# A change to a kernel

A Trainium2 kernel in raw Bass for eight cores. Each change is traced through the code before it is run; then its result is given, and at the end why.

## The inputs

From the reference program:

~~~python
kernel_name = 'mk_seq_postln_d1_jaxref_1024_e19dae'
def setup_inputs(seed: int = 0):
    np.random.seed(seed)
    _w = jnp.asarray
    def _L0_attn_setup():
        import jax, jax.numpy as jnp
        import numpy as np
        B, T, D, H = (4, 8192, 1024, 16)
        EPS = 1e-05
        key = jax.random.key(seed)
        ks = jax.random.split(key, 10)
        s = 1.0 / np.sqrt(D)
        return {'x': jax.random.normal(ks[0], (B, T, D), jnp.float32), 'Wq': jax.random.normal(ks[1], (D, D), jnp.float32) * s, 'bq': jax.random.normal(ks[2], (D,), jnp.float32) * 0.01, 'Wk': jax.random.normal(ks[3], (D, D), jnp.float32) * s, 'bk': jax.random.normal(ks[4], (D,), jnp.float32) * 0.01, 'Wv': jax.random.normal(ks[5], (D, D), jnp.float32) * s, 'bv': jax.random.normal(ks[6], (D,), jnp.float32) * 0.01, 'Wh': jax.random.normal(ks[7], (D, D), jnp.float32) * s, 'bh': jax.random.normal(ks[8], (D,), jnp.float32) * 0.01, 'gamma': jnp.ones((D,), jnp.float32), 'beta': jnp.zeros((D,), jnp.float32)}
    _L0_attn_in = _L0_attn_setup()
    def _L0_ffn_setup():
        import jax, jax.numpy as jnp
        import numpy as np
        EPS = 1e-05
        def _quantize(W):
            gamma = jnp.mean(jnp.abs(W))
            return jnp.clip(jnp.round(W / (gamma + EPS)), -1.0, 1.0)
        key = jax.random.key(seed)
        k_x, k_w1, k_b1, k_w2, k_b2 = jax.random.split(key, 5)
        n_embd = 1024
        d_ff = 4 * n_embd
        B, S = (4, 4096)
        bound1 = 1.0 / np.sqrt(n_embd)
        bound2 = 1.0 / np.sqrt(d_ff)
        x = jax.random.normal(k_x, (B, S, n_embd), dtype=jnp.float32)
        W1 = jax.random.uniform(k_w1, (d_ff, n_embd), jnp.float32, -bound1, bound1)
        b1 = jax.random.uniform(k_b1, (d_ff,), jnp.float32, -bound1, bound1)
        W2 = jax.random.uniform(k_w2, (n_embd, d_ff), jnp.float32, -bound2, bound2)
        b2 = jax.random.uniform(k_b2, (n_embd,), jnp.float32, -bound2, bound2)
        return {'x': x, 'W1': W1, 'b1': b1, 'W2': W2, 'b2': b2}
    _L0_ffn_in = _L0_ffn_setup()
    _d = {
        "L0_attn_x": _L0_attn_in["x"],
        "L0_attn_Wq": _L0_attn_in["Wq"],
        "L0_attn_bq": _L0_attn_in["bq"],
        "L0_attn_Wk": _L0_attn_in["Wk"],
        "L0_attn_bk": _L0_attn_in["bk"],
        "L0_attn_Wv": _L0_attn_in["Wv"],
        "L0_attn_bv": _L0_attn_in["bv"],
        "L0_attn_Wh": _L0_attn_in["Wh"],
        "L0_attn_bh": _L0_attn_in["bh"],
        "L0_attn_gamma": _L0_attn_in["gamma"],
        "L0_attn_beta": _L0_attn_in["beta"],
        "L0_ffn_W1": _L0_ffn_in["W1"],
        "L0_ffn_b1": _L0_ffn_in["b1"],
        "L0_ffn_W2": _L0_ffn_in["W2"],
        "L0_ffn_b2": _L0_ffn_in["b2"],
    }
    _x0 = _d["L0_attn_x"]
    _d["L0_attn_x"] = jax.random.normal(jax.random.fold_in(jax.random.key(seed), 1), (32, 2048, 1024), dtype=_x0.dtype)
    del _x0
    return _d
~~~

## The kernel

This version passes the check below. Parts that the changes do not touch are left out, as marked.

~~~python
import contextlib
import numpy as np
import concourse.bass as bass
import concourse.mybir as mybir
from concourse.bass_utils import run_bass_kernel_spmd
F32 = mybir.dt.float32
BF16 = mybir.dt.bfloat16
F16 = mybir.dt.float16
F8 = mybir.dt.float8e4
AF = mybir.ActivationFunctionType
ALU = mybir.AluOpType
AX = mybir.AxisListType
P = 128
# ... lines 14 to 18 left out
FCN = FF // P
EPS = 1e-5
NG = 16
XS = 256.0
# ... lines 23 to 27 left out
def build_nc(B, T):
    TPB = T // P
    NT = B * TPB
    NP = NT // 2
    PPB = TPB // 2
    NSUP = NT // 4
    GPP = 2 * FCN // NP
    assert T % 512 == 0 and 2 * FCN == GPP * NP
    nc = bass.Bass("TRN2", target_bir_lowering=False)
    x_d = nc.dram_tensor("x", [B, T, D], F32, kind="ExternalInput").ap()
# ... lines 38 to 44 left out
    out_d = nc.dram_tensor("out", [B, T, D], F32, kind="ExternalOutput").ap()
    x2_d = nc.dram_tensor("x2scr", [B, T, D], F32, kind="Internal").ap()
    aform_d = nc.dram_tensor("aform", [NP, P, XFW], F16, kind="Internal").ap()
    xform_d = nc.dram_tensor("xform", [NT // 2, P, XFW], F16, kind="Internal").ap()
    a_d = nc.dram_tensor("ascr", [B, P, 2048], BF16, kind="Internal").ap()
# ... lines 50 to 57 left out
    with contextlib.ExitStack() as es:
        def place(at, tensors):
            made = []
            for name, shape, dt, size in tensors:
                made.append(nc.alloc_sbuf_tensor_at(name, [P] + shape, dt, offset=at))
                at += (size + 63) // 64 * 64
            assert at <= nc.sbuf_usable_end, at - nc.sbuf_usable_end
            return made, at
        base = (nc.sbuf_base + 63) // 64 * 64
        (id32, ones32, ones16, b1c, sm, st_r, st_b, st_e, bnst, mv, gcol, bt, gc, m6, m6r, sel), base = place(
            base, [
# ... lines 69 to 72 left out
                ("bt", [DC, 2], F32, 64), ("gc", [DC], F32, 32), ("m6", [6], F32, 24), ("m6r", [6], F32, 24),
                ("sel", [8], F32, 32)])
        (WF, aXT, BROW, HR, KB0, KB1, KB2, VB0, VB1, VB2, aT), abase = place(base, [
            ("WF", [2, 7, 2, 4, 512], BF16, 114688), ("aXT", [56, P], F16, 14336), ("BROW", [2, 1024], BF16, 4096),
            ("HR", [1024], BF16, 2048)] + [(f"KB{i}", [1024], F32, 4096) for i in range(3)]
            + [(f"VB{i}", [1024], F32, 4096) for i in range(3)] + [("aT", [512], F32, 2048)])
        KB, VB = (KB0, KB1, KB2), (VB0, VB1, VB2)
        (aSTG, XA, XB, EK0, EK1, V160, V161, AST, GW), _ = place(abase, [
            ("aSTG", [14, 512], F16, 14336), ("XA", [1024], F32, 4096), ("XB", [1024], F32, 4096),
            ("EK0", [2048], BF16, 4096), ("EK1", [2048], BF16, 4096), ("V160", [2048], BF16, 4096),
# ... lines 83 to 89 stand in the diff
            + [(f"XR{i}", [1024], F32, 4096) for i in range(4)] + [("hc16", [6, NT], BF16, 12 * NT)])
        A_sb, Q16, QT, XR = (A0, A1), (Q160, Q161), (QT0, QT1), (XR0, XR1, XR2, XR3)
        (BR,), _ = place(abase - 2048 - 4096 * 4, [("BR", [1024], F32, 4096)])
        (R16,), _ = place(abase - 2048 - 4096, [("R16", [2, 1024], BF16, 4096)])
        (W1F, W2Q, HST, RING, XT, STG, XN0, XN1, RES0, RES1, SNAP, HC, T1B, b2b), _ = place(base, [
            ("W1F", [7, 4, 2048], F8, 57344), ("W2Q", [FCN, 1024], F8, 32768),
            ("HST", [NG, 2, 2, 256], BF16, 32768), ("RING", [NR, 2, 2, 256], BF16, NR * 2048),
# ... lines 97 to 101 left out
        XN, RES = (XN0, XN1), (RES0, RES1)
        qbase = base + 57344 + 32768
        (QL0, QL1, QL2, QL3, QLT, QA21), _ = place(qbase, [
# ... lines 105 to 107 left out
        def sem(name):
            return es.enter_context(nc.semaphore(name))
        P_K = es.enter_context(nc.psum_tensor("P_K", [P, 1024], F32))
        P_V = es.enter_context(nc.psum_tensor("P_V", [P, 1024], F32))
        P_A = es.enter_context(nc.psum_tensor("P_A", [P, 512], F32))
        P_SP = es.enter_context(nc.psum_tensor("P_SP", [P, 512], F32))
        P_T = es.enter_context(nc.psum_tensor("P_T", [P, 1024], F32))
# ... lines 115 to 117 left out
        P_O = (P_K, P_V)
        X_P, Y_P, Z_P = (P_A, P_SP), P_T[:, 0:512], P_T[:, 512:1024]
        d_c0, d_c1, d_c2, d_b1 = sem("d_c0"), sem("d_c1"), sem("d_c2"), sem("d_b1")
        d_xa, d_xb, d_gw, d_br = sem("d_xa"), sem("d_xb"), sem("d_gw"), sem("d_br")
        d_wl = (sem("d_wl0"), sem("d_wl1"))
        d_aform, d_axt = sem("d_aform"), (sem("d_axt0"), sem("d_axt1"), sem("d_axt2"))
        d_ast, d_ald = sem("d_ast"), (sem("d_ald0"), sem("d_ald1"))
        d_xr = (sem("d_xr0"), sem("d_xr1"), sem("d_xr2"), sem("d_xr3"))
        d_qst, d_qt = (sem("d_qst0"), sem("d_qst1")), (sem("d_qt0"), sem("d_qt1"))
        d_x2st = (sem("d_x2st0"), sem("d_x2st1"), sem("d_x2st2"), sem("d_x2st3"))
        d_out = (sem("d_out0"), sem("d_out1"))
        v_const, pe_br, v_brow = sem("v_const"), sem("pe_br"), sem("v_brow")
        s_ws, v_wcomb, s_whi, v_wf = sem("s_ws"), sem("v_wcomb"), sem("s_whi"), sem("v_wf")
        v_var, s_std, v_stat, s_xh = sem("v_var"), sem("s_std"), sem("v_stat"), sem("s_xh")
        v_acomb, s_ahi, v_alo = sem("v_acomb"), sem("s_ahi"), sem("v_alo")
        pe_2, pe_5, pe_7 = ((sem("pe_2a"), sem("pe_2b")), (sem("pe_5a"), sem("pe_5b")), (sem("pe_7a"), sem("pe_7b")))
        pe_3, pe_4 = (sem("pe_3a"), sem("pe_3b")), (sem("pe_4a"), sem("pe_4b"))
        pe_1, pe_6 = (sem("pe_1a"), sem("pe_1b")), (sem("pe_6a"), sem("pe_6b"))
        s_n1, s_n2, s_n3 = ((sem("s_n1a"), sem("s_n1b")), (sem("s_n2a"), sem("s_n2b")), (sem("s_n3a"), sem("s_n3b")))
        v_q11, v_q22 = (sem("v_q11a"), sem("v_q11b")), (sem("v_q22a"), sem("v_q22b"))
        v_q12, s_c21 = (sem("v_q12a"), sem("v_q12b")), (sem("s_c21a"), sem("s_c21b"))
        v_sub, s_exp, s_ehi, v_elo = sem("v_sub"), sem("s_exp"), sem("s_ehi"), sem("v_elo")
        v_vp, s_vhi, v_vlo, pe_a, v_asb = sem("v_vp"), sem("s_vhi"), sem("v_vlo"), sem("pe_a"), sem("v_asb")
        v_qn, pe_y, v_z0, v_zy = sem("v_qn"), sem("pe_y"), sem("v_z0"), sem("v_zy")
        v_var2, s_std2, v_fin, s_x2 = sem("v_var2"), sem("s_std2"), sem("v_fin"), sem("s_x2")
        s_gabs, v_gs, v_hc = sem("s_gabs"), sem("v_gs"), sem("v_hc")
        pe_gt, v_q, d_b2 = sem("pe_gt"), sem("v_q"), sem("d_b2")
        d_q = (sem("d_q0"), sem("d_q1"), sem("d_q2"), sem("d_q3"))
        d_xn, d_form, d_xt = (sem("d_xn0"), sem("d_xn1")), sem("d_form"), (sem("d_xt0"), sem("d_xt1"))
        v_comb, s_fhi, v_flo = sem("v_comb"), sem("s_fhi"), sem("v_flo")
        pe_p1, pe_p2, pe_p6, pe_p5, pe_p7, pe_p3, pe_p4 = (sem("pe_p1"), sem("pe_p2"), sem("pe_p6"), sem("pe_p5"),
                                                           sem("pe_p7"), sem("pe_p3"), sem("pe_p4"))
# ... lines 150 to 156 stand in the diff
        def c_sum(u): return sm[:, 48 + 16 * u:64 + 16 * u]
        def c_rcp(u): return sm[:, 80 + 16 * u:96 + 16 * u]
        GT0 = 112
        c128 = sm[:, 144:146]
        negc = sm[:, 146:148]
        epsc = sm[:, 151:152]
        SEL = ((sel[0:2, 0:1], sel[0:2, 1:2]), (sel[0:6, 2:3], sel[0:6, 3:4]))
# ... lines 164 to 171 left out
        F_P1, F_P2, F_P3, F_P4, F_P5, F_P6, F_P7 = range(7)
        FORMS = (F_P5, F_P1, F_P6, F_P7, F_P3, F_P2, F_P4)
        FPOS = {F_P1: 0, F_P2: 1, F_P6: 2, F_P5: 3, F_P7: 4, F_P3: 5, F_P4: 6}
        XGRP = ((0, 2), (2, 5), (5, 7))
        def tile_of(s, hi, sub):
            return 4 * s + 2 * sub + hi
# ... lines 178 to 184 left out
        def sync_program(sp):
            sp.dma_start(out=id32[:], in_=ident_d).then_inc(d_c0, 16)
            sp.dma_start(out=gc[:, :], in_=w_d["gamma"].rearrange("(c p) -> p c", p=P),
# ... lines 188 to 195 left out
            def aforms_in(n, grp):
# ... lines 197 to 199 left out
                if n >= 1:
                    sp.wait_ge((pe_2, pe_7, pe_3)[grp][1], n)
# ... lines 202 to 244 left out
            def forms_in(s):
                for u in range(2):
                    sp.wait_ge(d_form, 16 * (2 * s + u + 1))
                    if u == 0 and s >= 1:
                        sp.wait_ge(pe_p4, NG * s)
# ... lines 250 to 254 left out
            for s in range(NSUP):
                if s + 1 < NSUP:
                    tokens_in(2 * s + 2)
                forms_in(s)
                if s + 1 < NSUP:
                    forms_out(2 * s + 2)
                    tokens_in(2 * s + 3)
                    forms_out(2 * s + 3)
        def gpsimd_program(g):
            def x_in(q):
                if q >= 1:
                    g.wait_ge(v_alo, 7 * q)
                g.dma_start(out=XA[:, :], in_=rows(x_d, 2 * q)).then_inc(d_xa, 16)
                g.dma_start(out=XB[:, :], in_=rows(x_d, 2 * q + 1)).then_inc(d_xb, 16)
# ... lines 269 to 275 stand in the diff
            def bias_in(w):
                if w >= 1:
                    g.wait_ge(pe_br, 4 * w)
                g.dma_start(out=BR[0:1, :], in_=w_d[BIAS[w]].unsqueeze(0)).then_inc(d_br, 16)
            x_in(0)
            bias_in(0)
            for i in range(8):
                w_in(i)
                if i == 5:
                    bias_in(1)
# ... lines 286 to 304 stand in the diff
            for i in range(8, 16):
                w_in(i)
                if i == 13:
                    bias_in(3)
            def a_in(b):
                if b >= 2:
                    g.wait_ge(pe_y, TPB * (b - 1))
                g.dma_start(out=A_sb[b % 2][:, :, :].rearrange("p a b -> p (a b)"),
                            in_=a_d[b]).then_inc(d_ald[b % 2], 16)
# ... lines 314 to 317 left out
            g.wait_ge(d_ast, 16 * B)
            for b in range(min(2, B)):
                a_in(b)
            for p in range(NP + 2):
                if p >= 2 and (p - 2) % PPB == 0 and p - 2 >= PPB and (p - 2) // PPB + 1 < B:
                    a_in((p - 2) // PPB + 1)
                if 1 <= p <= NP:
                    for u in range(2):
                        m = 2 * (p - 1) + u
                        if m == 0:
                            g.wait_ge(v_wf, 7 * 16)
                        if m >= 4:
                            g.wait_ge(d_x2st[m % 4], 16 * (m // 4))
                        g.dma_start(out=XR[m % 4][:, :], in_=rows(x_d, tile_no(p - 1, u))).then_inc(d_xr[m % 4], 16)
                if p >= 2:
                    x2_out(p - 2, 0)
                if 1 <= p <= NP:
                    for u in range(2):
                        g.wait_ge(v_elo, 2 * (NP + p - 1) + u + 1)
                        g.dma_start(out=q_d[2 * (p - 1) + u], in_=Q16[u][:, :]).then_inc(d_qst[u], 16)
# ... lines 338 to 341 left out
            for e in range(NT):
                s, hi, sub = e // 4, (e // 2) % 2, e % 2
                if e >= 2:
                    g.wait_ge(d_out[e % 2], 16 * (e // 2))
                g.dma_start(out=RES[e % 2][:, :], in_=rows(x2_d, tile_of(s, hi, sub))).then_inc(d_res[e % 2], 16)
                g.wait_ge(d_res[e % 2], 16 * (e // 2 + 1))
                g.tensor_tensor(out=RES[e % 2][:, :], in0=RES[e % 2][:, :], in1=b2b[:, :],
                                op=ALU.add).then_inc(g_b2, 1)
                if e >= 1:
                    s1, hi1, sub1 = (e - 1) // 4, ((e - 1) // 2) % 2, (e - 1) % 2
                    g.wait_ge(v_o, e)
                    g.dma_start(out=rows(out_d, tile_of(s1, hi1, sub1)),
                                in_=RES[(e - 1) % 2][:, :]).then_inc(d_out[(e - 1) % 2], 16)
            g.wait_ge(v_o, NT)
            g.dma_start(out=rows(out_d, NT - 1), in_=RES[(NT - 1) % 2][:, :]).then_inc(d_out[(NT - 1) % 2], 16)
            g.wait_ge(d_out[0], 16 * (NT // 2))
            g.wait_ge(d_out[1], 16 * (NT // 2))
        def vector_program(v):
# ... lines 360 to 362 left out
            v.memset(AST[:], 0.0)
# ... lines 364 to 400 left out
            def aforms(q):
# ... lines 402 to 416 left out
                aform_lo(q, 5, F_P6, xal)
                v.drain()
                aform_lo(q, 6, F_P3, xah)
            def wform_lo(i, k, f, src):
                v.wait_ge(s_whi, 7 * i + k + 1)
                s, kc = (i // 4) % 2, i % 4
# ... lines 423 to 434 stand in the diff
                wform_lo(i, 0, F_P7, aT[:, :])
                v.drain()
                wform_lo(i, 1, F_P5, b12)
                wform_lo(i, 2, F_P1, b11)
                v.drain()
                v.tensor_tensor(out=b11, in0=b22, in1=b12, op=ALU.subtract).then_inc(v_wcomb, 1)
# ... lines 441 to 443 left out
                wform_lo(i, 4, F_P3, b22)
# ... lines 445 to 448 left out
            def bias_rows(w):
                rows_, out = ((2, BROW[0:2, w % 2, :]) if w < 3 else (6, HR[0:6, :]))
                sel_hi, sel_lo = SEL[0 if w < 3 else 1]
                v.wait_ge(pe_br, 4 * (w + 1))
# ... lines 453 to 470 left out
            def c12(s, n):
                dst = buf((KB, VB)[s], n, 1)[:, 512:1024]
                v.wait_ge(s_n2[s], n + 1)
                v.wait_ge(pe_3[s], n + 1)
# ... lines 475 to 499 left out
            def sm_elo(n, u):
                v.wait_ge(s_ehi, 2 * n + u + 1)
                v.tensor_tensor(out=EK[u][:, 1024:2048], in0=buf(KB, n, u)[:, :], in1=EK[u][:, 0:1024],
                                op=ALU.subtract).then_inc(v_elo, 1)
            def sm_vlo(n, u):
                v.wait_ge(s_vhi, 2 * n + u + 1)
                v.tensor_tensor(out=V16[u][:, 1024:2048], in0=buf(VB, n, u)[:, :], in1=V16[u][:, 0:1024],
                                op=ALU.subtract).then_inc(v_vlo, 1)
            def copy_A(b):
                v.wait_ge(pe_a, (b + 1) * TPB)
                if b >= 1:
                    v.wait_ge(d_ast, 16 * b)
                for lo in range(2):
                    for e in range(2):
                        hp = e * 64
                        src = P_T[hp:hp + 64, 0:512].rearrange("p (c w) -> p c w", w=64)
                        dst = [AST[hp:hp + 64, i, :].rearrange("p (c w) -> p c w", w=128)[:, :, hp:hp + 64]
# ... lines 517 to 519 left out
                        else:
                            ins = v.scalar_tensor_tensor(out=dst[1], in0=src, scalar=1.0 / XS, in1=dst[0],
                                                         op0=ALU.mult, op1=ALU.subtract)
                    v.drain()
                ins.then_inc(v_asb, 1)
# ... lines 525 to 537 left out
            for p in range(NP + 1):
                live, prev, ahead = p < NP, p >= 1, p + 2 < NP
                if p >= 2 and (p - 1) % PPB == 0:
                    copy_A((p - 1) // PPB - 1)
# ... lines 542 to 576 left out
            copy_A(B - 1)
# ... lines 578 to 601 left out
            def sm_qlo(p, u):
# ... lines 603 to 608 left out
                v.engine_nop().then_inc(v_elo, 1)
# ... lines 610 to 673 left out
            for w in range(2):
                ins = v.reduce_sum(out=sm[:, GT0 + w:GT0 + w + 1], in_=gcol[:, w * FCN:(w + 1) * FCN], axis=AX.X)
            ins.then_inc(v_gs, 1)
# ... lines 677 to 690 left out
            for k in range(4):
                a11, a12, a22 = W1F[:, F_P1, k, :], W1F[:, F_P2, k, :], W1F[:, F_P4, k, :]
                s4, s1, s2, s3 = W1F[:, F_P3, k, :], W1F[:, F_P5, k, :], W1F[:, F_P6, k, :], W1F[:, F_P7, k, :]
# ... lines 694 to 704 left out
            for n in range(16, 32):
                c = 2 * (n - 16)
                ternary(n, 1, W2Q[:, c:c + 2, :].rearrange("p c d -> p (c d)"))
            v.drain()
            xa, xb = XN0, XN1
            def form_src(f):
                return {F_P5: T1B[:, :], F_P1: xa[:, 0:512], F_P6: xa[:, 0:512], F_P7: xb[:, 0:512],
                        F_P3: xb[:, 512:1024], F_P2: xa[:, 512:1024], F_P4: xa[:, 512:1024]}[f]
# ... lines 713 to 734 left out
            def make_form(n, k):
                if k >= 1:
                    form_lo(n, k - 1)
                elif n >= 1:
                    v.wait_ge(d_form, 16 * n)
                if k < 7:
                    combine(n, k)
# ... lines 742 to 748 stand in the diff
                if hi == 0 and sub == 1:
                    v.wait_ge(pe_ring, NG * (s + 1))
                else:
                    v.wait_ge(pe_end, 3 * s + 1 + hi * (1 + sub))
                v.tensor_tensor(out=r[:, :], in0=r[:, :], in1=P_O[sub][:, :], op=ALU.add).then_inc(v_r2, 1)
                v.drain()
                for q in range(2):
# ... lines 756 to 761 stand in the diff
                v.scalar_tensor_tensor(out=mv[:, e % 2, 4:5], in0=mv[:, e % 2, 0:1], scalar=-1.0,
                                       in1=mv[:, e % 2, 3:4], op0=ALU.mult, op1=ALU.mult)
                v.drain()
                v.tensor_scalar(out=r[:, :], in0=r[:, :], scalar1=mv[:, e % 2, 3:4], scalar2=mv[:, e % 2, 4:5],
                                op0=ALU.mult, op1=ALU.add).then_inc(v_o, 1)
            for s in range(NSUP):
                for g in range(NG):
                    n = s * NG + g
                    hc = HC[:, n % 2, :, :]
                    v.wait_ge(pe_p2, n + 1)
                    v.wait_ge(s_1, n + 1)
                    v.tensor_tensor(out=hc[:, 0, :], in0=Y_P[:, 0:256], in1=SNAP[:, 0, :],
# ... lines 774 to 779 stand in the diff
                                    op=ALU.add).then_inc(v_c22, 1)
                    v.wait_ge(pe_p3, n + 1)
                    v.tensor_tensor(out=hc[:, 1, :], in0=Z_P[:, 0:256], in1=SNAP[:, 1, :],
                                    op=ALU.add).then_inc(v_c12, 1)
                    ring = RING[:, n % NR, :, :, :]
                    v.wait_ge(s_h22, n + 1)
                    v.wait_ge(s_h21, n + 1)
                    v.wait_ge(s_h1, n + 1)
                    if n >= NR:
                        v.wait_ge(pe_ring, n - NR + 1)
                    v.tensor_copy(out=ring[:, 0, :, :], in_=hc[:, 0:4:2, :])
                    v.drain()
# ... lines 792 to 804 stand in the diff
                a.activation(out=mv[:, :, 2], in_=mv[:, :, 1], func=AF.Sqrt, bias=epsc, scale=1.0).then_inc(s_std, 1)
            def xhat(q):
                a.wait_ge(v_stat, q + 1)
                a.activation(out=XA[:, :], in_=XA[:, :], func=AF.Identity, bias=st_b[:, 2 * q:2 * q + 1],
                             scale=st_r[:, 2 * q:2 * q + 1])
                a.activation(out=XB[:, :], in_=XB[:, :], func=AF.Identity, bias=st_b[:, 2 * q + 1:2 * q + 2],
                             scale=st_r[:, 2 * q + 1:2 * q + 2]).then_inc(s_xh, 1)
            def aform_hi(q, ks):
                xal, xah, xbl, xbh = XA[:, 0:512], XA[:, 512:1024], XB[:, 0:512], XB[:, 512:1024]
                for k in ks:
                    f, src, sums = ((F_P5, aT[:, :], 1), (F_P1, xal, 1), (F_P7, xbl, 2), (F_P2, xah, 2),
                                    (F_P4, xbh, 2), (F_P6, xal, 3), (F_P3, xah, 4))[k]
                    a.wait_ge(v_acomb, 4 * q + sums)
# ... lines 818 to 837 stand in the diff
                elif n < NP:
                    a.wait_ge(v_vlo, 2 * n + u + 1)
                else:
                    a.wait_ge(v_z0, 2 * (n - NP) + u + 1)
            def keep1(s, n):
                a.wait_ge(pe_1[s], n + 1)
                if n >= 2:
                    taken(s, n - 2, 1)
                a.copy(out=buf((KB, VB)[s], n, 1)[:, 0:512], in_=BX[s]).then_inc(s_n1[s], 1)
            def keep2(s, n):
                a.wait_ge(pe_6[s], n + 1)
                a.copy(out=buf((KB, VB)[s], n, 1)[:, 512:1024], in_=BX[s]).then_inc(s_n2[s], 1)
            def keep3(s, n):
# ... lines 851 to 853 left out
                a.copy(out=(KB, VB)[s][2][:, 512:1024], in_=BX[s]).then_inc(s_n3[s], 1)
            def c21(s, n):
                a.wait_ge(pe_4[s], n + 1)
                a.copy(out=(KB, VB)[s][2][:, 0:512], in_=BX[s]).then_inc(s_c21[s], 1)
            def exp(n, u):
                kb = buf(KB, n, u)
                a.wait_ge(v_sub, 2 * n + u + 1)
                a.activation(out=kb[:, :], in_=kb[:, :], func=AF.Exp, scale=1.0 / XS).then_inc(s_exp, 1)
                a.drain()
            def ek_hi(n, u):
                if n >= 1:
                    a.wait_ge(pe_a, 2 * (n - 1) + u + 1)
                a.copy(out=EK[u][:, 0:1024], in_=buf(KB, n, u)[:, :]).then_inc(s_ehi, 1)
            def v_hi(n, u):
                a.wait_ge(v_vp, 2 * n + u + 1)
                a.copy(out=V16[u][:, 0:1024], in_=buf(VB, n, u)[:, :]).then_inc(s_vhi, 1)
            def gabs(t):
                a.wait_ge(d_gw, 16 * (t + 1))
                a.activation(out=GW[:, :], in_=GW[:, :], func=AF.Abs, accum_out=gcol[:, t:t + 1]).then_inc(s_gabs, 1)
            a.wait_ge(v_const, 1)
            a.wait_ge(d_c1, 16)
# ... lines 875 to 891 stand in the diff
                if live:
                    keep1(1, p)
                if prev:
                    ek_hi(p - 1, 0)
                if live:
                    keep2(0, p)
                if prev:
                    v_hi(p - 1, 0)
                if ahead:
# ... lines 901 to 906 stand in the diff
                    keep3(0, p)
                if ahead:
                    xhat(p + 2)
                if live:
                    keep3(1, p)
                if prev:
# ... lines 913 to 916 left out
                if ahead:
                    aform_hi(p + 2, range(3))
                if live:
                    c21(1, p)
                if ahead:
                    aform_hi(p + 2, range(3, 7))
# ... lines 923 to 930 stand in the diff
                    a.wait_ge(d_qst[u], 16 * p)
                a.copy(out=Q16[u][:, 0:1024], in_=buf(KB, NP + p, u)[:, :]).then_inc(s_ehi, 1)
            def sqrt2(p, u):
                t = tile_no(p, u)
                a.wait_ge(v_var2, 2 * p + u + 1)
                a.activation(out=mv[:, u, 2:3], in_=mv[:, u, 1:2], func=AF.Sqrt, bias=st_e[:, t:t + 1],
                             scale=1.0).then_inc(s_std2, 1)
            def x2(p, u):
                m = 2 * p + u
                a.wait_ge(v_fin, m + 1)
                a.activation(out=XR[m % 4][:, :], in_=XR[m % 4][:, :], func=AF.Identity, bias=mv[:, u, 4:5],
                             scale=mv[:, u, 3:4]).then_inc(s_x2, 1)
# ... lines 943 to 975 left out
            def form_hi(n, k):
                f = FORMS[k]
                src = {F_P5: T1B[:, :], F_P1: XN0[:, 0:512], F_P6: XN0[:, 0:512], F_P7: XN1[:, 0:512],
                       F_P3: XN1[:, 512:1024], F_P2: XN0[:, 512:1024], F_P4: XN0[:, 512:1024]}[f]
# ... lines 980 to 982 left out
                a.activation(out=STG[:, 2 * f, :], in_=src, func=AF.Copy, scale=XS).then_inc(s_fhi, 1)
            def sqrt3(e):
                a.wait_ge(v_var3, e + 1)
                a.activation(out=mv[:, e % 2, 2:3], in_=mv[:, e % 2, 1:2], func=AF.Sqrt, bias=epsc,
                             scale=1.0).then_inc(s_std3, 1)
# ... lines 988 to 991 left out
            for s in range(NSUP):
                for g in range(NG):
                    n = s * NG + g
# ... lines 995 to 997 left out
                    if n >= 1:
                        a.wait_ge(v_c11, n)
                    a.copy(out=SNAP[:, 0, :], in_=xp[:, 0:256]).then_inc(s_1, 1)
                    a.wait_ge(pe_p6, n + 1)
                    if n >= 1:
                        a.wait_ge(v_c12, n)
# ... lines 1004 to 1009 stand in the diff
                    a.activation(out=hc[:, 3, :], in_=hc[:, 3, :], func=AF.Relu, bias=b1c[:, NG + g:NG + g + 1],
                                 scale=1.0 / XS).then_inc(s_h22, 1)
                    a.wait_ge(pe_p4, n + 1)
                    if n >= 2:
                        a.wait_ge(v_ring, n - 1)
                    a.activation(out=hc[:, 2, :], in_=xp[:, 0:256], func=AF.Relu, bias=b1c[:, NG + g:NG + g + 1],
                                 scale=1.0 / XS).then_inc(s_h21, 1)
# ... lines 1017 to 1023 stand in the diff
                w, kc = i // 4, i % 4
                m = 2 if w < 3 else 6
                pe.wait_ge(d_wl[i % 2], 32 * (i // 2 + 1))
                if kc == 0 and w >= 1:
                    pe.wait_ge(v_brow, w)
                    if w == 2:
                        pe.wait_ge(v_asb, B)
                for c in range(2):
                    for nh in range(2):
                        ins = pe.matmul(out=P_T[0:m, nh * 512:(nh + 1) * 512],
                                        lhsT=bt[:, kc + 4 * c, :] if w < 3 else m6[:, :],
                                        rhs=WL[i % 2][:, c, nh * 512:(nh + 1) * 512],
                                        start=kc == 0 and c == 0, stop=False, skip_group_check=True)
                if kc == 3:
                    pe.wait_ge(d_br, 16 * (w + 1))
                    for nh in range(2):
                        ins = pe.matmul(out=P_T[0:m, nh * 512:(nh + 1) * 512],
                                        lhsT=ones32[0:1, 0:2] if w < 3 else m6r[0:1, :],
                                        rhs=BR[0:1, nh * 512:(nh + 1) * 512], start=False, stop=True,
                                        skip_group_check=True)
                ins.then_inc(pe_br, 1)
            def bias(s, half, bank, start):
                pe.matmul(out=bank, lhsT=ones16[0:2, 0:128], rhs=BROW[0:2, s, half * 512:(half + 1) * 512],
                          start=start, stop=False, skip_group_check=True)
            def product(s, f, bank, start, stop):
                for kc in range(4):
                    for xp, wp in ((0, 0), (1, 0), (0, 1)):
                        ins = pe.matmul(out=bank, lhsT=aXT[:, (2 * FPOS[f] + xp) * 4 + kc, :],
                                        rhs=WF[:, s, f, wp, kc, :], start=start and kc == 0 and (xp, wp) == (0, 0),
                                        stop=stop and kc == 3 and wp == 1, skip_group_check=True)
                return ins
            def outer_A(p, u):
                m = 2 * p + u
                first, last = p % PPB == 0 and u == 0, p % PPB == PPB - 1 and u == 1
                pe.wait_ge(v_elo, m + 1)
                pe.wait_ge(v_vlo, m + 1)
                if first and p >= 1:
                    pe.wait_ge(v_asb, p // PPB)
                for h in range(H):
                    hp = (h % 2) * 64
                    for pi, (lo, ro) in enumerate(((0, 0), (1024, 0), (0, 1024))):
                        ins = pe.matmul(out=P_T[hp:hp + 64, (h // 2) * 64:(h // 2) * 64 + 64],
# ... lines 1066 to 1069 left out
                                        tile_position=(0, hp), skip_group_check=True)
                ins.then_inc(pe_a, 1)
            def q_times_A(p, u):
                m = 2 * p + u
                b = p // PPB
# ... lines 1075 to 1078 left out
                for nh in range(2):
                    pe.matmul(out=P_T[:, nh * 512:(nh + 1) * 512], lhsT=QT[u][:, 16, :],
                              rhs=HR[:, nh * 512:(nh + 1) * 512], start=True, stop=False, skip_group_check=True)
                for c in range(DC):
                    for lo, ro in ((0, 0), (1, 0), (0, 1)):
                        ins = pe.matmul(out=P_T[:, c * 128:(c + 1) * 128], lhsT=QT[u][:, 8 * lo + c, :],
                                        rhs=A_sb[b % 2][:, ro, c * 128:c * 128 + 128],
                                        start=False, stop=c % 4 == 3 and ro == 1, skip_group_check=True)
                ins.then_inc(pe_y, 1)
# ... lines 1088 to 1090 left out
            for n in range(2 * NP):
# ... lines 1092 to 1099 left out
                for s in range(2):
                    biased = not (plain and s == 1)
                    if p == 0:
                        pe.wait_ge(v_wf, 28 * (2 * ps + s + 1))
# ... lines 1104 to 1138 left out
                for s in range(2):
                    pe.wait_ge(v_q22[s], n + 1)
                    product(s, F_P3, BZ[s], False, True).then_inc(pe_3[s], 1)
# ... lines 1142 to 1149 left out
            def product(f, g, out, start, stop, done):
                for kc in range(4):
                    for part in range(2):
                        ins = pe.matmul(out=out[:, 0:256], lhsT=W1F[:, f, kc, g * 128:(g + 1) * 128],
                                        rhs=XT[:, (2 * f + part) * 4 + kc, :],
                                        start=start and kc == 0 and part == 0,
                                        stop=stop and kc == 3 and part == 1, skip_group_check=True)
                ins.then_inc(done, 1)
            def second_lo(s, g, frm, to):
                n = s * NG + g
# ... lines 1160 to 1167 stand in the diff
                                    rhs=W2Q[:, g + NG * ft, nh * 512:(nh + 1) * 512],
                                    start=g == 0 and ft == 0 and part == 0,
                                    stop=g == NG - 1 and ft == 1 and part == 1, skip_group_check=True)
                    if m == 7 and g == NG - 1:
# ... lines 1172 to 1192 stand in the diff
                    pe.wait_ge(d_xt[u], 16 * (s + 1))
                for g in range(NG):
                    n = s * NG + g
                    xp = X_P[n % 2]
                    if n >= 2:
                        pe.wait_ge(s_h21, n - 1)
                    product(F_P1, g, xp, True, False, pe_p1)
# ... lines 1200 to 1226 stand in the diff
                sync_program(h)
            @block.gpsimd
            def _(h):
                gpsimd_program(h)
            @block.vector
            def _(h):
                vector_program(h)
            @block.scalar
            def _(h):
                scalar_program(h)
            @block.tensor
            def _(h):
# ... lines 1239 to 1269 left out
~~~

## The check

Each version is built for the chip and then run in the instruction-level simulator with its race detector on. The run must end, and the outputs must be finite and agree with the reference within bounds. A version can fail by a data race, a semaphore race, a deadlock, NaN or inf, wrong values, a read of memory that it has not written, or a refusal by the build. The simulator fills memory that was never written with NaN and refuses most reads of bytes that still belong to an earlier tile.

## Change 1, to the kernel above

~~~diff
--- before.py
+++ after.py
@@ -83,7 +83,9 @@
             ("V161", [2048], BF16, 4096), ("AST", [2, 1024], BF16, 4096), ("GW", [1024], F32, 4096)])
         EK, V16 = (EK0, EK1), (V160, V161)
         (WL0, WL1), _ = place(abase + 14336 + 8192, [("WL0", [2, 1024], F32, 8192), ("WL1", [2, 1024], F32, 8192)])
-        WL = (WL0, WL1)
+        (WS0,), _ = place(abase - 2048 - 4096 * 6, [("WS0", [2, 1024], F32, 8192)])
+        (WS1,), _ = place(abase - 2048 - 4096 * 3, [("WS1", [2, 1024], F32, 8192)])
+        WL, WS = (WL0, WL1), (WS0, WS1)
         (A0, A1, Q160, Q161, QT0, QT1, XR0, XR1, XR2, XR3, hc16), _ = place(abase, [
             ("A0", [2, 1024], BF16, 4096), ("A1", [2, 1024], BF16, 4096), ("Q160", [QW], BF16, 2 * QW),
             ("Q161", [QW], BF16, 2 * QW), ("QT0", [QW // P, P], BF16, 2 * QW), ("QT1", [QW // P, P], BF16, 2 * QW)]
@@ -150,7 +152,7 @@
         s_1, s_2, s_3, s_h1, s_h21, s_h22 = (sem("s_1"), sem("s_2"), sem("s_3"), sem("s_h1"), sem("s_h21"),
                                              sem("s_h22"))
         v_c11, v_c22, v_c12, v_ring, v_store = sem("v_c11"), sem("v_c22"), sem("v_c12"), sem("v_ring"), sem("v_store")
-        pe_ring, pe_end = sem("pe_ring"), sem("pe_end")
+        pe_ring, pe_end, pe_most = sem("pe_ring"), sem("pe_end"), sem("pe_most")
         d_res, g_b2 = (sem("d_res0"), sem("d_res1")), sem("g_b2")
         v_r2, v_var3, s_std3, v_o = sem("v_r2"), sem("v_var3"), sem("s_std3"), sem("v_o")
         def c_max(u): return sm[:, 16 + 16 * u:32 + 16 * u]
@@ -269,7 +271,8 @@
             def w_in(i):
                 w, kc = i // 4, i % 4
                 if i >= 2:
-                    g.wait_ge(v_wf, 7 * (i - 1))
+                    g.wait_ge(s_ws, i - 1)
+                    g.wait_ge(pe_br, i - 1)
                 for c in range(2):
                     g.dma_start(out=WL[i % 2][:, c, :],
                                 in_=w_d[WNAMES[w]][(kc + 4 * c) * P:(kc + 4 * c + 1) * P, :]).then_inc(d_wl[i % 2], 16)
@@ -286,19 +289,17 @@
             if NP > 1:
                 x_in(1)
             for p in range(NP):
-                if p + 2 < NP:
-                    x_in(p + 2)
-                if p >= 2 and (p - 1) % PPB == 0:
-                    b = (p - 1) // PPB - 1
-                    g.wait_ge(v_asb, b + 1)
-                    g.dma_start(out=a_d[b], in_=AST[:, :, :].rearrange("p a b -> p (a b)")).then_inc(d_ast, 16)
                 for t in range(GPP * p, GPP * (p + 1)):
                     if t >= 1:
                         g.wait_ge(s_gabs, t)
                     tile = w1_tile(t) if t < FCN else w2_tile(t - FCN)
                     g.dma_start(out=GW[:, :], in_=tile).then_inc(d_gw, 16)
-            if PPB * B > 1 and (NP - 1) % PPB == 0:
-                pass
+                    if t == GPP * p and p + 2 < NP:
+                        x_in(p + 2)
+                    if t == GPP * p and p >= 2 and (p - 1) % PPB == 0:
+                        b = (p - 1) // PPB - 1
+                        g.wait_ge(v_asb, b + 1)
+                        g.dma_start(out=a_d[b], in_=AST[:, :, :].rearrange("p a b -> p (a b)")).then_inc(d_ast, 16)
             g.wait_ge(v_asb, B)
             g.dma_start(out=a_d[B - 1], in_=AST[:, :, :].rearrange("p a b -> p (a b)")).then_inc(d_ast, 16)
             bias_in(2)
@@ -423,12 +424,9 @@
                 v.tensor_tensor(out=WF[:, s, f, 1, kc, :], in0=src, in1=WF[:, s, f, 0, kc, :],
                                 op=ALU.subtract).then_inc(v_wf, 1)
             def wforms(i):
-                w = WL[i % 2]
+                w = WS[i % 2]
                 b11, b12, b21, b22 = w[:, 0, 0:512], w[:, 0, 512:1024], w[:, 1, 0:512], w[:, 1, 512:1024]
-                if i < 12:
-                    v.wait_ge(s_ws, i + 1)
-                else:
-                    v.wait_ge(pe_br, i + 1)
+                v.wait_ge(s_ws, i + 1)
                 v.tensor_tensor(out=aT[:, :], in0=b22, in1=b12, op=ALU.subtract).then_inc(v_wcomb, 1)
                 v.drain()
                 v.tensor_tensor(out=b12, in0=b12, in1=b11, op=ALU.subtract).then_inc(v_wcomb, 1)
@@ -742,7 +740,7 @@
             for n in range(2):
                 for k in range(8):
                     make_form(n, k)
-            def finish(e):
+            def finish_sum(e):
                 s, hi, sub = e // 4, (e // 2) % 2, e % 2
                 r = RES[e % 2]
                 v.wait_ge(g_b2, e + 1)
@@ -756,6 +754,8 @@
                     v.bn_stats(out=bnst[:, e % 2, 6 * q:6 * q + 6], in_=r[:, q * 512:(q + 1) * 512])
                 v.drain()
                 v.bn_aggr(out=mv[:, e % 2, 0:2], in_=bnst[:, e % 2, :]).then_inc(v_var3, 1)
+            def finish_norm(e):
+                r = RES[e % 2]
                 v.wait_ge(s_std3, e + 1)
                 v.reciprocal(out=mv[:, e % 2, 3:4], in_=mv[:, e % 2, 2:3])
                 v.drain()
@@ -774,6 +774,8 @@
                                     op=ALU.add).then_inc(v_c11, 1)
                     if s + 1 < NSUP:
                         make_form(2 * s + 2 + g // 8, g % 8)
+                    if g == 2 and s >= 1:
+                        finish_norm(4 * s - 1)
                     v.wait_ge(pe_p7, n + 1)
                     v.wait_ge(s_3, n + 1)
                     v.tensor_tensor(out=hc[:, 3, :], in0=Z_P[:, 0:256], in1=SNAP[:, 2, :],
@@ -792,13 +794,18 @@
                     v.tensor_tensor(out=ring[:, 1, :, :], in0=hc[:, 0:4:2, :], in1=ring[:, 0, :, :],
                                     op=ALU.subtract).then_inc(v_ring, 1)
                     if g == 0 and s >= 1:
+                        v.wait_ge(pe_most, s)
+                    if g == 12 and s >= 1:
                         v.wait_ge(pe_end, 3 * s)
                     v.tensor_copy(out=HST[:, g, 0, :, :], in_=hc[:, 1:4:2, :])
                     v.drain()
                     v.tensor_tensor(out=HST[:, g, 1, :, :], in0=hc[:, 1:4:2, :], in1=HST[:, g, 0, :, :],
                                     op=ALU.subtract).then_inc(v_store, 1)
-                for e in range(4 * s, 4 * s + 4):
-                    finish(e)
+                    if g == 1 and s >= 1:
+                        finish_sum(4 * s - 1)
+                for e in range(4 * s, 4 * s + (4 if s == NSUP - 1 else 3)):
+                    finish_sum(e)
+                    finish_norm(e)
         def scalar_program(a):
             def sqrt1(q):
                 a.wait_ge(v_var, q + 1)
@@ -818,20 +825,33 @@
                     if k == 0 and q >= 1:
                         a.wait_ge(d_aform, 16 * q)
                     a.copy(out=aSTG[:, 2 * FPOS[f], :], in_=src).then_inc(s_ahi, 1)
-            def wforms_hi(i):
-                w, s, kc = WL[i % 2], (i // 4) % 2, i % 4
-                if i < 12:
-                    a.wait_ge(pe_br, i + 1)
-                    a.activation(out=w[:, 0, :], in_=w[:, 0, :], func=AF.Identity, scale=gc[:, kc:kc + 1])
-                    a.activation(out=w[:, 1, :], in_=w[:, 1, :], func=AF.Identity,
-                                 scale=gc[:, kc + 4:kc + 5]).then_inc(s_ws, 1)
+            def wscale(i):
+                kc = i % 4
+                a.wait_ge(d_wl[i % 2], 32 * (i // 2 + 1))
+                if i == 8:
+                    a.wait_ge(v_elo, 2 * NP)
+                    a.wait_ge(v_vlo, 2 * NP)
+                for c in range(2):
+                    if i < 12:
+                        ins = a.activation(out=WS[i % 2][:, c, :], in_=WL[i % 2][:, c, :], func=AF.Identity,
+                                           scale=gc[:, kc + 4 * c:kc + 4 * c + 1])
+                    else:
+                        ins = a.copy(out=WS[i % 2][:, c, :], in_=WL[i % 2][:, c, :])
+                ins.then_inc(s_ws, 1)
+            def wforms_hi(i, more):
+                w, s, kc = WS[i % 2], (i // 4) % 2, i % 4
                 if i == 8 or i == 12:
                     a.wait_ge(pe_4[s], NP)
+                    a.wait_ge(pe_3[s], NP)
                 b11, b12, b21, b22 = w[:, 0, 0:512], w[:, 0, 512:1024], w[:, 1, 0:512], w[:, 1, 512:1024]
                 for f, src, sums in ((F_P7, aT[:, :], 1), (F_P5, b12, 2), (F_P1, b11, 2), (F_P2, b21, 2),
                                      (F_P3, b22, 2), (F_P6, b11, 3), (F_P4, b21, 4)):
                     a.wait_ge(v_wcomb, 4 * i + sums)
                     a.copy(out=WF[:, s, f, 0, kc, :], in_=src).then_inc(s_whi, 1)
+                    if f == F_P3 and more:
+                        if i >= 1:
+                            a.wait_ge(v_wf, 7 * i)
+                        wscale(i + 1)
             def taken(s, n, u):
                 if s == 0:
                     a.wait_ge(v_elo, 2 * n + u + 1)
@@ -875,17 +895,17 @@
             sqrt1(0)
             xhat(0)
             aform_hi(0, range(7))
+            wscale(0)
             for i in range(8):
-                wforms_hi(i)
+                wforms_hi(i, i < 7)
             if NP > 1:
                 sqrt1(1)
                 xhat(1)
                 aform_hi(1, range(7))
+            a.wait_ge(v_wf, 7 * 8)
             for p in range(NP + 1):
                 live, prev, ahead = p < NP, p >= 1, p + 2 < NP
                 if live:
-                    for t in range(GPP * p, GPP * p + GPP // 2):
-                        gabs(t)
                     keep1(0, p)
                 if prev:
                     exp(p - 1, 0)
@@ -901,6 +921,8 @@
                     sqrt1(p + 2)
                 if live:
                     keep2(1, p)
+                    for t in range(GPP * p, GPP * p + GPP // 2):
+                        gabs(t)
                 if prev:
                     exp(p - 1, 1)
                 if live:
@@ -923,8 +945,9 @@
                 if live:
                     for t in range(GPP * p + GPP // 2, GPP * (p + 1)):
                         gabs(t)
+            wscale(8)
             for i in range(8, 16):
-                wforms_hi(i)
+                wforms_hi(i, i < 15)
             def q_hi(p, u):
                 a.wait_ge(v_qn, 2 * p + u + 1)
                 if p >= 1:
@@ -1004,6 +1027,8 @@
                     a.copy(out=SNAP[:, 1, :], in_=xp[:, 0:256]).then_inc(s_2, 1)
                     if s + 1 < NSUP and g % 8 < 7:
                         form_hi(2 * s + 2 + g // 8, g % 8)
+                    if g == 2 and s >= 1:
+                        sqrt3(4 * s - 1)
                     a.wait_ge(pe_p7, n + 1)
                     a.copy(out=SNAP[:, 2, :], in_=xp[:, 0:256]).then_inc(s_3, 1)
                     a.wait_ge(v_c22, n + 1)
@@ -1017,7 +1042,7 @@
                     a.wait_ge(v_c12, n + 1)
                     a.activation(out=hc[:, 0:2, :], in_=hc[:, 0:2, :], func=AF.Relu, bias=b1c[:, g:g + 1],
                                  scale=1.0 / XS).then_inc(s_h1, 1)
-                for e in range(4 * s, 4 * s + 4):
+                for e in range(4 * s, 4 * s + (4 if s == NSUP - 1 else 3)):
                     sqrt3(e)
         def tensor_program(pe):
             def bias_row(i):
@@ -1160,8 +1185,10 @@
                 if frm == 0:
                     pe.wait_ge(v_ring, n + 1)
                     if g == 0 and s >= 1:
+                        pe.wait_ge(v_r2, 4 * s - 1)
+                for m in range(frm, to):
+                    if m == 8 and g == 0 and s >= 1:
                         pe.wait_ge(v_r2, 4 * s)
-                for m in range(frm, to):
                     sub, ft, part, nh = m // 8, m // 4 % 2, m // 2 % 2, m % 2
                     ins = pe.matmul(out=P_O[sub][:, nh * 512:(nh + 1) * 512],
                                     lhsT=RING[:, n % NR, part, ft, sub * 128:(sub + 1) * 128],
@@ -1172,21 +1199,28 @@
                         ins.then_inc(pe_end, 1)
                     if m == 15:
                         ins.then_inc(pe_ring, 1)
-            def second_hi(s, sub):
-                if sub == 0:
-                    pe.wait_ge(v_store, NG * (s + 1))
-                pe.wait_ge(v_r2, 4 * s + sub + 1)
-                for g in range(NG):
-                    for ft in range(2):
-                        for part in range(2):
-                            for nh in range(2):
-                                ins = pe.matmul(out=P_O[sub][:, nh * 512:(nh + 1) * 512],
-                                                lhsT=HST[:, g, part, ft, sub * 128:(sub + 1) * 128],
-                                                rhs=W2Q[:, g + NG * ft, nh * 512:(nh + 1) * 512],
-                                                start=g == 0 and ft == 0 and part == 0,
-                                                stop=g == NG - 1 and ft == 1 and part == 1,
-                                                skip_group_check=True)
-                ins.then_inc(pe_end, 1)
+            def second_hi(s, sub, frm, to):
+                if frm == 0:
+                    if sub == 0:
+                        pe.wait_ge(v_store, NG * (s + 1))
+                    pe.wait_ge(v_r2, 4 * s + sub + 1)
+                for m in range(frm, to):
+                    g, ft, part, nh = m // 8, m // 4 % 2, m // 2 % 2, m % 2
+                    ins = pe.matmul(out=P_O[sub][:, nh * 512:(nh + 1) * 512],
+                                    lhsT=HST[:, g, part, ft, sub * 128:(sub + 1) * 128],
+                                    rhs=W2Q[:, g + NG * ft, nh * 512:(nh + 1) * 512],
+                                    start=g == 0 and ft == 0 and part == 0,
+                                    stop=g == NG - 1 and ft == 1 and part == 1,
+                                    skip_group_check=True)
+                    if m == 95 and sub == 1:
+                        ins.then_inc(pe_most, 1)
+                    if m == 127:
+                        ins.then_inc(pe_end, 1)
+            def second(s, g, frm, to):
+                if g >= 2:
+                    second_lo(s, g - 2, frm, to)
+                elif s >= 1:
+                    second_hi(s - 1, 1, 96 + 16 * g + frm, 96 + 16 * g + to)
             pe.wait_ge(v_q, 32)
             for s in range(NSUP):
                 for u in range(2):
@@ -1200,27 +1234,24 @@
                     if n >= 1:
                         pe.wait_ge(v_c11, n)
                     product(F_P2, g, Y_P, True, True, pe_p2)
-                    if g >= 2:
-                        second_lo(s, g - 2, 0, 4)
+                    second(s, g, 0, 4)
                     pe.wait_ge(s_1, n + 1)
                     product(F_P6, g, xp, False, False, pe_p6)
                     if n >= 1:
                         pe.wait_ge(v_c12, n)
                     product(F_P5, g, Z_P, True, False, pe_p5)
-                    if g >= 2:
-                        second_lo(s, g - 2, 4, 8)
+                    second(s, g, 4, 8)
                     pe.wait_ge(s_2, n + 1)
                     product(F_P7, g, xp, False, False, pe_p7)
-                    if g >= 2:
-                        second_lo(s, g - 2, 8, 16)
+                    second(s, g, 8, 16)
                     pe.wait_ge(v_c22, n + 1)
                     product(F_P3, g, Z_P, False, True, pe_p3)
                     pe.wait_ge(s_3, n + 1)
                     product(F_P4, g, xp, False, True, pe_p4)
                 second_lo(s, NG - 2, 0, 16)
                 second_lo(s, NG - 1, 0, 16)
-                second_hi(s, 0)
-                second_hi(s, 1)
+                second_hi(s, 0, 0, 128)
+                second_hi(s, 1, 0, 128 if s == NSUP - 1 else 96)
         with nc.Block() as block:
             @block.sync
             def _(h):
~~~

### Trace

1. Hunks in order.
 - Placement: WS0 at `abase - 2048 - 4096 * 6`, WS1 at `abase - 2048 - 4096 * 3`, 8192 bytes each.
 - New semaphore `pe_most`.
 - `w_in` waits `s_ws` and `pe_br` instead of `v_wf`.
 - GpSimd main loop: `x_in(p + 2)` and the AST store move behind the first GW load.
 - Vector `wforms` works on WS and waits only `s_ws`.
 - `finish` is split; tile 4s+3 is finished inside s+1 (sum at g=1, norm at g=2). HST waits change.
 - Scalar: `wscale` copies WL to WS; `wforms_hi` drops its `pe_br` wait; `gabs` moves; `sqrt3(4s-1)` moves to g=2.
 - Tensor: the last 32 matmuls of `second_hi(s,1)` move into s+1, g=0 and 1; `second_lo` splits its `v_r2` wait.

2. Addresses. Below abase: aT takes 2048, then VB2, VB1, VB0, KB2, KB1, KB0 at 4096 each. WS0 = [-26624,-18432) = KB0 and KB1. WS1 = [-14336,-6144) = VB0 and VB1. BR = KB2, R16 = VB2. Setup uses are disjoint.

3. Does WS collide with KB/VB in the main loop? After i=7, Scalar executes `a.wait_ge(v_wf, 7 * 8)` before `keep1(0, 0)`, so Vector's reads are over. Before `wscale(8)`, `v_elo` and `v_vlo` reach 2*NP, so KB/VB are drained. `keep1(1, NP)` follows PE's `v_wf` 112. `keep1(0, NP)` follows only `v_wf` 84 through PE, but Scalar has already passed `v_wcomb` 64 in `wforms_hi(15)`. Vector raises that inside `wforms(15)`, behind every read of WS0 in `wforms(14)`. Closed on Vector's FIFO order, which the Trainium skill states.

4. WS rotation and `w_in`. `wscale(i+1)` overwrites the slot of i-1 after `v_wf` 7*i. At i=7 it is not called (`i < 7`). `w_in(2)` waits `s_ws` 1 and `pe_br` 1; `w_in(15)` waits 14 and 14. Both readers of WL[i-2] have finished. Cycle? `wscale(i+1)` needs `w_in(i+1)`, which needs `s_ws` i, already given, and `pe_br` i. `bias_row(4)` needs `v_brow` 1, for which `bias_rows(0)` itself waits `pe_br` 4. No cycle.

5. WS values. For i<12 the scale is `gc[:, kc + 4 * c]`, the old pair of columns; for i>=12 it is a plain copy, as W 3 was unscaled. PE still reads raw WL. `scale` is a legal [P,1] operand. Values close.

6. Which orders did the removed `pe_br` waits give? Formerly Scalar (i<12) and Vector (i>=12) waited `pe_br` i+1, so `v_wf` 7*16 implied that all sixteen bias rows had read WL. Now `wforms` waits `s_ws`, which comes from `wscale`, which waits `d_wl` alone. Who relies on `v_wf` for the reuse of WL? The address question is WL0 = [abase+22528, +30720), WL1 = [+30720, +38912).

7. First reuse: EK/V16 lie on WL. `ek_hi(0,0)` is behind `keep1` and `exp`, so behind PE's products. Those use BROW, which comes from the bias rows; the placement of the first eight `bias_row` calls is in omitted lines, but the products need their result. No failure is shown here. `w_in(8)` follows `v_asb` B, hence all `pe_a`.

8. Second reuse: the phase-two placement. A0, A1 take 8192. QW: QT is indexed to 16 in `QT[u][:, 16, :]`, so 17 blocks of 128 columns, 4352 bytes per buffer (a multiple of 64); four of them give 17408. XR0 starts at +25600, XR1 at +29696, XR2 at +33792, XR3 at +37888. XR0 lies in WL0; XR1 spans the end of WL0 and 3072 bytes of WL1.
 GpSimd writes XR0 and XR1 at p=1 behind `if m == 0: g.wait_ge(v_wf, 7 * 16)`; `m >= 4` waits do not apply yet. On its own queue GpSimd last waited `pe_br` 14 in `w_in(15)`, which covers bias rows 0 to 13. The reads at issue are `bias_row(14)` of WL0 and `bias_row(15)` of WL1, `rhs=WL[i % 2][:, c, ...]`.

9. Does some other path from `v_wf` 112 lead back to `pe_br` 16? Vector's last lo forms wait `s_whi`; Scalar's his wait `v_wcomb`, and for i=12 `pe_4[1]` and `pe_3[1]`, which are phase-one products. `wscale(15)` waits `d_wl[1]` 256. `bias_rows(2)` gives `pe_br` 12. Only `bias_rows(3)` waits `pe_br` 16; its call is in omitted lines. Its result HR is needed only by `q_times_A`, so nothing printed makes it precede `wforms(15)`. `a_in(0)` and `a_in(1)` wait nothing. No printed path orders the XR loads after PE's reads of rows 14 and 15.

10. Is the wait removed one that the schedule makes harmless? PE's rows are short beside the fourteen form operations of i=15, so on many schedules PE is done first. But PE can be late in principle: `bias_row(12)` waits `v_brow` 3, and `bias_row(15)` waits `d_br` 64. Timing is not an edge, and XR1 against WL1 is a write against a read.

11. QT1 [+21248, +25600) also touches WL0. Its load follows the Q store, which follows phase-two products, which stand in PE's queue behind the bias rows that feed HR and BROW. That path has PE order; XR does not.

12. GW reorder. With B=4, T=2048 per core, NP=32 and GPP=2. At p=0, t=0 loads at once, then `x_in(2)` waits `v_alo` 14. At p=9, t=18 waits `s_gabs` 18, from Scalar's iteration 8; then `x_in(11)`, then `v_asb` 1, then t=19. Scalar's `sqrt1(11)` precedes `gabs(18)` and needs `x_in(11)`, which is issued before the wait for `s_gabs` 19. At p=31 there is no `x_in`. No deadlock.

13. FFN tail. `second(s, 0, 0, 16)` runs m=96..111, g=1 runs 112..127, so `pe_end` reaches 3s there. Those read HST groups 12 to 15. Vector writes groups 0 to 11 behind `pe_most` s (m=95, all lower matmuls before it) and 12 upward behind `pe_end` 3s. `finish_sum(4s-1)` at g=1 waits `pe_end` 3s, which does not need `v_r2` 4s. `second_lo` at g=2 starts P_O[0] behind `v_r2` 4s-1 and P_O[1] behind `v_r2` 4s at m=8. Closed.

14. Deferred norm: `sqrt3(4s-1)` and `finish_norm(4s-1)` both sit at g=2, after the form steps and before `pe_p7`; the sum was at g=1. GpSimd's add for tile 4s-1 needs only `v_o` 4s-2 and its store. In the last s all four tiles finish at the end. No cycle.

15. Weighing. The FFN rework, WS and GW orders close. The one edge lost is PE's read of WL before the XR loads: `v_wf` 112 no longer carries `pe_br` 16. It would be restored only if the unseen call of `bias_rows(3)` precedes the final `wforms`. The forecast is a data race between the DMA into XR0/XR1 and `bias_row(14)`/`bias_row(15)`, held with moderate confidence for that unseen order.

Verdict before the run: it fails with a data race (chance of passing: 40 in 100).

### Result

The version failed with a data race.

~~~text
RaceCondition: Single-core race (core 0)
WRITE(XR0_89) without proper synchronization with prior op READ(WL0_79) which is PE instruction #8704, but this WRITE is only synchronized with PE instructions through #8702. The current op is SDMA packets on SWDGE queue 0 (qPoolDynamic) engines 0,1,2,3,4,5,6,7,8,9,10,11,12,13,14,15 (#170 on engine 0).
Prior Instruction I-32065 :  PE Matmult out=[dt.float32@P_T_set+512:[[1024, 6], [1, 512]]] in=[dt.float32@WL0_79_set+512:[[2048, 128], [1, 512]], dt.float32@m6_56_set:[[6, 128], [1, 6]]] start_tensor_calc=False stop_tensor_calc=False tile_size=(128, 32) tile_position=(0, 0) 
Current Instruction I-1461 :  PL DMACopy out=[dt.float32@XR0_89_set:[[1024, 128], [1, 1024]]] in=[dt.float32@x_set+131072:[[1024, 128], [1, 1024]]] queue=qPoolDynamic mode=Copy oob_is_err=True cce_op=AluOpType.bypass single_packet=False ant_dge_precooked=False  update:S[d_xr0]+=16
~~~

## Trying a fix

Step 8 found it. `WRITE(XR0_89)` is the `m == 0` load; PE #8704 is likely `bias_row(14)`, `c` 0, `nh` 1: it reads WL0 bytes 2048 to 4095, and XR0 starts at byte 3072. #8702 likely ends row 13. `pe_br` 16 is missing.

~~~diff
--- before.py
+++ after.py
@@ -328,4 +328,5 @@
                         if m == 0:
                             g.wait_ge(v_wf, 7 * 16)
+                            g.wait_ge(pe_br, 16)
                         if m >= 4:
                             g.wait_ge(d_x2st[m % 4], 16 * (m // 4))
~~~

`pe_br` 16 covers PE's reads in rows 14 and 15 before XR0 is written. XR1 to XR3, and the Q stores that precede the QT1 load, stand later in GpSimd's queue. All `w_in` and `bias_in(3)` stand earlier, so the wait feeds no cycle; formerly `v_wf` 112 implied it. The remaining risk is a race hidden behind this one, in the early reuse of WL by EK and V16 or in the FFN tail. Chance of passing: 85 in 100.

The patched version passed the check.

The run confirms that ordering the XR loads after PE's bias rows is enough for the check; the patched version was not run on a chip. The patch cures the fault and takes back no part of the change. XR0 needs rows 0 to 14 only, yet also waits for row 15, as it did before the change. That the QT1 load follows the Q stores rests on left-out lines. The code shows no other place to mend.

## Why change 1 failed

A semaphore orders a later write only after the readers whose completion it carries. Before the change, `wforms` waited `pe_br` i+1 from i=12 on, and Scalar's `wforms_hi` did so below 12, so `v_wf` 7*16 carried PE's bias rows as well.

The rule comes from the message and the code; the Trainium skill's big-picture page also calls unsynchronised access to the same memory a real hazard. A chip that ran PE late could feed x into HR (not run).

The trace in hindsight. The forecast of the trace was right. Steps 6, 8 and 9 decided it. Steps 8 and 9 hold, and so does step 6 but for one word: `wscale` does not wait `d_wl` alone, since at i=8 it also waits `v_elo` and `v_vlo`, which carry nothing of rows 14 and 15.

Step 9's open doubt, the unseen call of `bias_rows(3)`, is settled: no order from it reaches the XR load. Steps 7 and 11 rested on left-out lines for where the bias rows stand in PE's queue. The companion fault, XR1 over WL1 and row 15, is named by no message; the same added wait orders it in the patched version.

To carry over. When a consumer is moved to a copy of a buffer and its wait changes, check every later reuse of the original buffer's bytes, under any other name, that relied on that consumer's semaphore to cover the buffer's other readers.
